# Expert FFN phase (`run_dispatched`): the down-projection output path and its semaphores handled per 128-row half instead of per 256-row slot

A Trainium2 kernel in raw Bass, reviewed for correctness before it was run.

## The reference

~~~python
import numpy as np
import jax
import jax.numpy as jnp
def _softmax(x, axis=-1):
    return jax.nn.softmax(x, axis=axis)
def _gelu(x):
    return jax.nn.gelu(x, approximate=True)
def _silu(x):
    return jax.nn.silu(x)
def _sigmoid(x):
    return jax.nn.sigmoid(x)
def _layernorm(x, axis=-1, eps=1e-05):
    m = jnp.mean(x, axis=axis, keepdims=True)
    v = jnp.var(x, axis=axis, keepdims=True)
    return (x - m) / jnp.sqrt(v + eps)
def _scatter_add(tgt, idx, src, axis=0):
    return tgt.at[idx].add(src)
def _segment_sum(src, seg, n):
    return jax.ops.segment_sum(src, seg, n)
kernel_name = 'mk_hybrid_d1_jaxref_r8_083d00'
def setup_inputs(seed: int=0):
    np.random.seed(seed)
    _w = jnp.asarray
    def _L0_attn_a_setup():
        import jax, jax.numpy as jnp
        import numpy as np
        B, S, E, H, ML = (4, 128, 128, 16, 256)
        HD = E // H
        def _layernorm(x, g, b, eps=1e-05):
            m = x.mean(-1, keepdims=True)
            v = ((x - m) ** 2).mean(-1, keepdims=True)
            return (x - m) * jax.lax.rsqrt(v + eps) * g + b
        def _causal_mask(size, rel_pos):
            flipped = jnp.flip(rel_pos[:, :size], -1)
            neg_inf = jnp.full((rel_pos.shape[0], size), -jnp.inf, rel_pos.dtype)
            padded = jnp.concatenate([flipped, neg_inf], axis=-1)
            idx = jnp.arange(size)[None, :] - jnp.arange(size)[:, None] + size - 1
            return padded[:, idx]
        key = jax.random.key(seed)
        ks = jax.random.split(key, 8)
        s = 0.02
        return {'x': jax.random.normal(ks[0], (B, S, E), dtype=jnp.float32), 'rel_pos': jax.random.normal(ks[1], (H, ML), dtype=jnp.float32), 'in_proj_w': jax.random.normal(ks[2], (3 * E, E), dtype=jnp.float32) * s, 'in_proj_b': jnp.zeros((3 * E,), jnp.float32), 'out_w': jax.random.normal(ks[3], (E, E), dtype=jnp.float32) * s, 'out_b': jnp.zeros((E,), jnp.float32), 'w1': jax.random.normal(ks[4], (4 * E, E), dtype=jnp.float32) * s, 'b1': jnp.zeros((4 * E,), jnp.float32), 'w2': jax.random.normal(ks[5], (E, 4 * E), dtype=jnp.float32) * s, 'b2': jnp.zeros((E,), jnp.float32), 'ln1_g': jnp.ones((E,), jnp.float32), 'ln1_b': jnp.zeros((E,), jnp.float32), 'ln2_g': jnp.ones((E,), jnp.float32), 'ln2_b': jnp.zeros((E,), jnp.float32)}
    _L0_attn_a_in = _L0_attn_a_setup()
    def _L0_attn_b_setup():
        import jax, jax.numpy as jnp
        import numpy as np
        B, T, D, H = (8, 512, 128, 128)
        LN_EPS = 1e-05
        def _log_g(a):
            return jnp.where(a >= 0, jnp.log(jax.nn.relu(a) + 0.5), -jax.nn.softplus(-a))
        def _reference_tuple_inner(x, Wz, bz, Wh, bh, gamma, beta):
            k = jnp.einsum('btd,dh->bth', x, Wz) + bz
            log_coeffs = -jax.nn.softplus(k)
            log_z = -jax.nn.softplus(-k)
            log_tilde_h = _log_g(jnp.einsum('btd,dh->bth', x, Wh) + bh)
            log_values = log_z + log_tilde_h
            a_star = jnp.cumsum(log_coeffs, axis=1)
            log_h = a_star + jax.lax.cumlogsumexp(log_values - a_star, axis=1)
            h = jnp.exp(log_h)
            mean = jnp.mean(h, axis=-1, keepdims=True)
            var = jnp.mean(jnp.square(h - mean), axis=-1, keepdims=True)
            out = (h - mean) * jax.lax.rsqrt(var + LN_EPS) * gamma + beta
            out = out + x
            hidden = h[:, -1]
            return (out, hidden)
        key = jax.random.key(seed)
        ks = jax.random.split(key, 3)
        x = jax.random.normal(ks[0], (B, T, D), dtype=jnp.float32)
        Wz = jax.random.normal(ks[1], (D, H), dtype=jnp.float32) / np.sqrt(D)
        Wh = jax.random.normal(ks[2], (D, H), dtype=jnp.float32) / np.sqrt(D)
        bz = jnp.zeros((H,), dtype=jnp.float32)
        bh = jnp.zeros((H,), dtype=jnp.float32)
        gamma = jnp.ones((H,), dtype=jnp.float32)
        beta = jnp.zeros((H,), dtype=jnp.float32)
        return {'x': x, 'Wz': Wz, 'bz': bz, 'Wh': Wh, 'bh': bh, 'gamma': gamma, 'beta': beta}
    _L0_attn_b_in = _L0_attn_b_setup()
    def _L0_ffn_setup():
        import jax, jax.numpy as jnp
        import numpy as np
        D_MODEL, D_FF, N_EXPERTS, TOP_K = (128, 256, 8, 2)
        B, S = (2, 256)
        key = jax.random.key(seed)
        ks = jax.random.split(key, 6)
        sd = 1.0 / np.sqrt(D_MODEL)
        sf = 1.0 / np.sqrt(D_FF)
        return {'x': jax.random.normal(ks[0], (B, S, D_MODEL), jnp.float32), 'router_w': jax.random.normal(ks[1], (N_EXPERTS, D_MODEL), jnp.float32) * sd, 'gate_w': jax.random.normal(ks[2], (N_EXPERTS, D_MODEL, D_FF), jnp.float32) * sd, 'gate_b': jnp.zeros((N_EXPERTS, D_FF), jnp.float32), 'up_w': jax.random.normal(ks[3], (N_EXPERTS, D_MODEL, D_FF), jnp.float32) * sd, 'up_b': jnp.zeros((N_EXPERTS, D_FF), jnp.float32), 'down_w': jax.random.normal(ks[4], (N_EXPERTS, D_FF, D_MODEL), jnp.float32) * sf, 'down_b': jnp.zeros((N_EXPERTS, D_MODEL), jnp.float32)}
    _L0_ffn_in = _L0_ffn_setup()
    _d = {'L0_attn_a_x': _L0_attn_a_in['x'], 'L0_attn_a_rel_pos': _L0_attn_a_in['rel_pos'], 'L0_attn_a_in_proj_w': _L0_attn_a_in['in_proj_w'], 'L0_attn_a_in_proj_b': _L0_attn_a_in['in_proj_b'], 'L0_attn_a_out_w': _L0_attn_a_in['out_w'], 'L0_attn_a_out_b': _L0_attn_a_in['out_b'], 'L0_attn_a_w1': _L0_attn_a_in['w1'], 'L0_attn_a_b1': _L0_attn_a_in['b1'], 'L0_attn_a_w2': _L0_attn_a_in['w2'], 'L0_attn_a_b2': _L0_attn_a_in['b2'], 'L0_attn_a_ln1_g': _L0_attn_a_in['ln1_g'], 'L0_attn_a_ln1_b': _L0_attn_a_in['ln1_b'], 'L0_attn_a_ln2_g': _L0_attn_a_in['ln2_g'], 'L0_attn_a_ln2_b': _L0_attn_a_in['ln2_b'], 'L0_attn_b_Wz': _L0_attn_b_in['Wz'], 'L0_attn_b_bz': _L0_attn_b_in['bz'], 'L0_attn_b_Wh': _L0_attn_b_in['Wh'], 'L0_attn_b_bh': _L0_attn_b_in['bh'], 'L0_attn_b_gamma': _L0_attn_b_in['gamma'], 'L0_attn_b_beta': _L0_attn_b_in['beta'], 'L0_ffn_router_w': _L0_ffn_in['router_w'], 'L0_ffn_gate_w': _L0_ffn_in['gate_w'], 'L0_ffn_gate_b': _L0_ffn_in['gate_b'], 'L0_ffn_up_w': _L0_ffn_in['up_w'], 'L0_ffn_up_b': _L0_ffn_in['up_b'], 'L0_ffn_down_w': _L0_ffn_in['down_w'], 'L0_ffn_down_b': _L0_ffn_in['down_b']}
    _x0 = _d['L0_attn_a_x']
    _d['L0_attn_a_x'] = jax.random.normal(jax.random.fold_in(jax.random.key(seed), 1), (32, 256, 128), dtype=_x0.dtype)
    del _x0
    return _d
def reference(L0_attn_a_x, L0_attn_a_rel_pos, L0_attn_a_in_proj_w, L0_attn_a_in_proj_b, L0_attn_a_out_w, L0_attn_a_out_b, L0_attn_a_w1, L0_attn_a_b1, L0_attn_a_w2, L0_attn_a_b2, L0_attn_a_ln1_g, L0_attn_a_ln1_b, L0_attn_a_ln2_g, L0_attn_a_ln2_b, L0_attn_b_Wz, L0_attn_b_bz, L0_attn_b_Wh, L0_attn_b_bh, L0_attn_b_gamma, L0_attn_b_beta, L0_ffn_router_w, L0_ffn_gate_w, L0_ffn_gate_b, L0_ffn_up_w, L0_ffn_up_b, L0_ffn_down_w, L0_ffn_down_b):
    def _L0_attn_a_ref(x, rel_pos, in_proj_w, in_proj_b, out_w, out_b, w1, b1, w2, b2, ln1_g, ln1_b, ln2_g, ln2_b):
        import jax, jax.numpy as jnp
        import numpy as np
        B, S, E, H, ML = (4, 128, 128, 16, 256)
        HD = E // H
        def _layernorm(x, g, b, eps=1e-05):
            m = x.mean(-1, keepdims=True)
            v = ((x - m) ** 2).mean(-1, keepdims=True)
            return (x - m) * jax.lax.rsqrt(v + eps) * g + b
        def _causal_mask(size, rel_pos):
            flipped = jnp.flip(rel_pos[:, :size], -1)
            neg_inf = jnp.full((rel_pos.shape[0], size), -jnp.inf, rel_pos.dtype)
            padded = jnp.concatenate([flipped, neg_inf], axis=-1)
            idx = jnp.arange(size)[None, :] - jnp.arange(size)[:, None] + size - 1
            return padded[:, idx]
        b, s, e = x.shape
        xn = _layernorm(x, ln1_g, ln1_b)
        qkv = xn @ in_proj_w.T + in_proj_b
        q, k, v = jnp.split(qkv, 3, axis=-1)
        q = q.reshape(b, s, H, HD).transpose(0, 2, 1, 3)
        k = k.reshape(b, s, H, HD).transpose(0, 2, 1, 3)
        v = v.reshape(b, s, H, HD).transpose(0, 2, 1, 3)
        mask = _causal_mask(s, rel_pos)
        scores = jnp.einsum('bhqd,bhkd->bhqk', q, k) / np.sqrt(HD) + mask[None]
        attn = jax.nn.softmax(scores, axis=-1)
        o = jnp.einsum('bhqk,bhkd->bhqd', attn, v)
        o = o.transpose(0, 2, 1, 3).reshape(b, s, e)
        att_out = o @ out_w.T + out_b
        x = x + att_out
        xm = _layernorm(x, ln2_g, ln2_b)
        mlp = jax.nn.relu(xm @ w1.T + b1) @ w2.T + b2
        return x + mlp
    def _L0_attn_b_ref(x, Wz, bz, Wh, bh, gamma, beta):
        import jax, jax.numpy as jnp
        import numpy as np
        B, T, D, H = (8, 512, 128, 128)
        LN_EPS = 1e-05
        def _log_g(a):
            return jnp.where(a >= 0, jnp.log(jax.nn.relu(a) + 0.5), -jax.nn.softplus(-a))
        def _reference_tuple_inner(x, Wz, bz, Wh, bh, gamma, beta):
            k = jnp.einsum('btd,dh->bth', x, Wz) + bz
            log_coeffs = -jax.nn.softplus(k)
            log_z = -jax.nn.softplus(-k)
            log_tilde_h = _log_g(jnp.einsum('btd,dh->bth', x, Wh) + bh)
            log_values = log_z + log_tilde_h
            a_star = jnp.cumsum(log_coeffs, axis=1)
            log_h = a_star + jax.lax.cumlogsumexp(log_values - a_star, axis=1)
            h = jnp.exp(log_h)
            mean = jnp.mean(h, axis=-1, keepdims=True)
            var = jnp.mean(jnp.square(h - mean), axis=-1, keepdims=True)
            out = (h - mean) * jax.lax.rsqrt(var + LN_EPS) * gamma + beta
            out = out + x
            hidden = h[:, -1]
            return (out, hidden)
        return _reference_tuple_inner(x, Wz, bz, Wh, bh, gamma, beta)[0]
    def _L0_ffn_ref(x, router_w, gate_w, gate_b, up_w, up_b, down_w, down_b):
        import jax, jax.numpy as jnp
        import numpy as np
        D_MODEL, D_FF, N_EXPERTS, TOP_K = (128, 256, 8, 2)
        B, S = (2, 256)
        b, s, d = x.shape
        xf = x.reshape(b * s, d)
        n = xf.shape[0]
        router_logits = xf @ router_w.T
        probs = jax.nn.softmax(router_logits, axis=-1)
        topv, topi = jax.lax.top_k(probs, TOP_K)
        mask = jnp.zeros_like(probs).at[jnp.arange(n)[:, None], topi].set(1.0)
        probs = probs * mask
        probs = probs / (probs.sum(axis=-1, keepdims=True) + 1e-09)
        g = jnp.einsum('nd,edf->nef', xf, gate_w) + gate_b
        u = jnp.einsum('nd,edf->nef', xf, up_w) + up_b
        h = jax.nn.silu(g) * u
        expert_out = jnp.einsum('nef,efd->ned', h, down_w) + down_b
        y = jnp.einsum('ne,ned->nd', probs, expert_out)
        return y.reshape(b, s, d)
    x = L0_attn_a_x
    x = x + _L0_attn_a_ref(_layernorm(x, axis=-1), L0_attn_a_rel_pos, L0_attn_a_in_proj_w, L0_attn_a_in_proj_b, L0_attn_a_out_w, L0_attn_a_out_b, L0_attn_a_w1, L0_attn_a_b1, L0_attn_a_w2, L0_attn_a_b2, L0_attn_a_ln1_g, L0_attn_a_ln1_b, L0_attn_a_ln2_g, L0_attn_a_ln2_b)
    x = x + _L0_ffn_ref(_layernorm(x, axis=-1), L0_ffn_router_w, L0_ffn_gate_w, L0_ffn_gate_b, L0_ffn_up_w, L0_ffn_up_b, L0_ffn_down_w, L0_ffn_down_b)
    x = x + _L0_attn_b_ref(_layernorm(x, axis=-1), L0_attn_b_Wz, L0_attn_b_bz, L0_attn_b_Wh, L0_attn_b_bh, L0_attn_b_gamma, L0_attn_b_beta)
    x = x + _L0_ffn_ref(_layernorm(x, axis=-1), L0_ffn_router_w, L0_ffn_gate_w, L0_ffn_gate_b, L0_ffn_up_w, L0_ffn_up_b, L0_ffn_down_w, L0_ffn_down_b)
    return x
_drawn_inputs = setup_inputs
def setup_inputs(seed=0):
    import zlib
    import numpy as np
    out = dict(_drawn_inputs(seed))
    spreads = {'L0_attn_a_in_proj_b': (0.0, 0.351),
     'L0_attn_a_out_b': (0.0, 0.1),
     'L0_attn_a_b1': (0.0, 0.1),
     'L0_attn_a_b2': (0.0, 0.1),
     'L0_attn_a_ln1_g': (1.0, 0.6),
     'L0_attn_a_ln1_b': (0.0, 0.67),
     'L0_attn_a_ln2_g': (1.0, 0.6),
     'L0_attn_a_ln2_b': (0.0, 0.574),
     'L0_attn_b_bz': (0.0, 0.438),
     'L0_attn_b_bh': (0.0, 0.1),
     'L0_attn_b_gamma': (1.0, 0.2),
     'L0_attn_b_beta': (0.0, 0.1),
     'L0_ffn_gate_b': (0.0, 0.1),
     'L0_ffn_up_b': (0.0, 0.1),
     'L0_ffn_down_b': (0.0, 0.1)}
    factors = {'L0_attn_a_rel_pos': 4.726, 'L0_attn_a_in_proj_w': 3.751}
    for name, (base, spread) in spreads.items():
        noise = np.random.default_rng([zlib.crc32(name.encode()), seed]).standard_normal(out[name].shape)
        drawn = base * np.exp(spread * noise) if base else spread * noise
        out[name] = jnp.asarray(drawn.astype(out[name].dtype))
    for name, factor in factors.items():
        out[name] = (out[name] * factor).astype(out[name].dtype)
    return out
~~~

## The kernel before

This version passed the check below.

Parts that the change does not touch are left out, as marked.

~~~python
import concourse.bass as bass
from concourse import mybir
from contextlib import ExitStack, contextmanager
F32 = mybir.dt.float32
F32R = mybir.dt.float32r
BF16 = mybir.dt.bfloat16
F16 = mybir.dt.float16
I32 = mybir.dt.int32
ALU = mybir.AluOpType
ACT = mybir.ActivationFunctionType
AXX = mybir.AxisListType.X
P = 128
EPS = 1e-5
MASKED = -1.0e30
class Chain:
    def __init__(self, engine, semaphore):
        self.engine, self.semaphore, self.base, self.n = engine, semaphore, 0, 0
    def start(self, base):
        self.base, self.n = base, 0
    def mark(self, instruction):
        self.n += 1
        instruction.then_inc(self.semaphore, 1)
# ... lines 23 to 35 left out
def phase(nc):
    made = []
    def sem(name):
        made.append(nc.alloc_semaphore(name=name))
# ... lines 40 to 60 left out
def build(nc, ins, out):
    s = Shapes(ins["L0_attn_a_x"], ins["L0_attn_a_rel_pos"], ins["L0_attn_a_w1"], ins["L0_ffn_gate_w"])
    assert s.E == P and s.QT == 2 and s.H == 16 and s.HD == 8 and s.NE == 8
    with ExitStack() as kept:
        xres = kept.enter_context(nc.sbuf_tensor("xres", [P, s.TILES, s.E], F32))
        ident = kept.enter_context(nc.sbuf_tensor("ident", [P, P], F32))
        identb = kept.enter_context(nc.sbuf_tensor("identb", [P, P], BF16))
        w = {name: kept.enter_context(nc.sbuf_tensor(name, shape, dt)) for name, shape, dt in (
# ... lines 69 to 72 left out
        shares = [kept.enter_context(nc.sbuf_tensor(f"share{i}", [P, 2, s.TILES], F32)) for i in range(2)]
        slots_dram = nc.dram_tensor("expert_rows", (s.NE * s.CAP + s.NE * s.Q, s.ROW), F32, kind="Internal").ap()
        pads_dram = nc.dram_tensor("pad_rows", (s.NE * s.Q, s.ROW), F32, kind="Internal").ap()
        choice_dram = nc.dram_tensor("choice_rows", (2 * s.N + 2 * s.NE * s.Q, s.E), F32, kind="Internal").ap()
# ... lines 77 to 84 left out
class Dispatch:
    def __init__(self, nc, ctx, s, tag, w, share, depth):
        self.nc, self.s, self.w, self.share, self.last = nc, s, w, share, 0
        def sb(name, shape, dt=F32):
            return ctx.enter_context(nc.sbuf_tensor(tag + name, shape, dt))
        NE = s.NE
# ... lines 91 to 98 left out
    def per_tile(self, x):
        return x.rearrange("p (t a) -> p t a", a=1).broadcast_to([P, 4, self.s.NE])
    def per_expert(self, x, n=4):
        return x.rearrange("p (a e) -> p a e", a=1).broadcast_to([P, n, self.s.NE])
    def then(self, ch, op):
        self.last = ch.mark(op)
# ... lines 105 to 163 left out
    def spread_places(self, ch):
        self.then(ch, self.nc.vector.tensor_tensor(
            self.prod[:].rearrange("p k t e -> p k (t e)"), self.hot[:].rearrange("p k t e -> p k (t e)"),
            self.pos[:].rearrange("p (a t) e -> p a (t e)", a=1).broadcast_to([P, 2, 4 * self.s.NE]), ALU.mult))
    def sum_places(self, ch):
        ch.wait(self.last)
        self.then(ch, self.nc.vector.reduce_sum(self.index_f[:], self.prod[:], AXX))
    def labels(self, ring):
        E = self.s.E
# ... lines 173 to 180 left out
def slot_tables(nc, ctx, s, tag, w):
    def sb(name, shape, dt=F32):
        return ctx.enter_context(nc.sbuf_tensor(tag + name, shape, dt))
    NE, ST, V = s.NE, s.SLOTS, nc.vector
    count, tiles_i, tiles_f = sb("t_count", [P, NE]), sb("t_tiles_i", [P, NE], I32), sb("t_tiles_f", [P, NE])
    ends, unit, ge = sb("t_ends", [P, NE]), sb("t_unit", [P, NE]), sb("t_ge", [1, ST, NE])
    ex_f, st_f, ex_w, ex_h = sb("t_ex", [1, ST]), sb("t_st", [1, ST]), sb("t_ex_w", [1, ST // 4]), sb("t_ex_h", [1, ST // 4])
    def per_slot(x):
        return x.rearrange("p (t a) -> p t a", a=1).broadcast_to([1, ST, NE])
    def across(x):
        return x.rearrange("p (a e) -> p a e", a=1).broadcast_to([1, ST, NE])
    def make(ch):
        tilesf = w["tilesf"][:]
# ... lines 194 to 209 left out
        fours = ex_f[:].rearrange("p (b u) -> p b u", u=4)
        ch.step(V.tensor_tensor(fours, fours, w["bits"][:].rearrange("p (a u) -> p a u", a=1).broadcast_to([1, ST // 4, 4]), ALU.mult))
        ch.step(V.reduce_sum(ex_w[:], fours, AXX))
        ch.step(V.tensor_copy(ex_h[:], ex_w[:]))
        ch.step(V.scalar_tensor_tensor(ex_w[:, 0:ST // 4 - 1], ex_h[:, 1:ST // 4], float(NE ** 4), ex_h[:, 0:ST // 4 - 1],
                                       ALU.mult, ALU.add))
        return V.tensor_copy(w["expert"][:], ex_w[:])
    return make
def attention(nc, ctx, s, ins, xres, ident, identb, w, share, slots_dram, pads_dram):
    H, HD, FF, B = s.H, s.HD, s.FF, s.B
    LANE = 32
    PAIRS = H // 2
    SLOTS = LANE // HD
    VW = 32
    RING = 3
    QUADS = H // 4
    BK = 3 * P
    ON_PE = ()
    ON_DVE = tuple(j for j in range(PAIRS) if j not in ON_PE)
    def sb(name, shape, dt=F32):
        return ctx.enter_context(nc.sbuf_tensor(name, shape, dt))
    def sem(name):
        return ctx.enter_context(nc.semaphore(name))
# ... lines 233 to 238 left out
    DEPTH = 8
# ... lines 240 to 258 left out
    with ExitStack() as c2:
        def sb2(name, shape, dt=F32):
            return c2.enter_context(nc.sbuf_tensor(name, shape, dt))
        def sem2(name):
            return c2.enter_context(nc.semaphore(name))
# ... lines 264 to 277 left out
        pw = [c2.enter_context(nc.psum_tensor(f"pw{i}", [P, 512], F32)) for i in range(4)]
        scratch = nc.dram_tensor("rel_padded", (H, 3 * P), F32, kind="Internal").ap()
        hankel = bass.AP(tensor=scratch.tensor, offset=0, ap=[[1, P], [3 * P, H], [1, 2 * P]])
        loaded = sem2("weights_loaded")
        rel_in, rel_out, rel_tab = sem2("rel_loaded"), sem2("rel_stored"), sem2("hankel_loaded")
# ... lines 283 to 287 left out
        NLOADS = 17
        def col(name):
            return ins[name].rearrange("(p a) -> p a", a=1)
        def row(name):
            t = ins[name]
            return bass.AP(tensor=t.tensor, offset=t.offset, ap=[[0, P], [1, t.shape[0]]])
        inb_dram = ins["L0_attn_a_in_proj_b"]
        def spread_col(c):
            return bass.AP(tensor=inb_dram.tensor, offset=inb_dram.offset + c * s.E,
                           ap=[[HD, 4], [1, HD], [4 * HD, 4], [1, 1]])
        with nc.Block() as block:
# ... lines 299 to 317 left out
            def _(act):
# ... lines 319 to 335 left out
                act.wait_ge(loaded, 16 * (len(loads) + 2))
                assert len(loads) + 2 == NLOADS + 1
                for j in range(PAIRS):
                    act.wait_ge(taken, 3 + j + 1)
# ... lines 340 to 487 left out
    dT = sb("dT", [P, 2 * P])
    hT = sb("hT", [P, FF // P, 2 * P])
    score_banks = ctx.enter_context(nc.psum_tensor("score_banks", [P, 2, 512], F32))
    max_banks = ctx.enter_context(nc.psum_tensor("max_banks", [P, 2, 512], F32))
    bankTW = ctx.enter_context(nc.psum_tensor("bankTW", [P, 2, 512], F32))
    bankO = ctx.enter_context(nc.psum_tensor("bankO", [P, 2, 512], F32))
# ... lines 494 to 512 left out
    FIRST, FULL = -3, 10
    T_USES = {"xmT": 2, "up": 2, "ot": 1, "row": 4, "oT": 1, "max": -1, "project": -3}
    W_USES = {"project": -2, "up": 2, "ot": 1, "router": 4, "norm": -3, "rank": 7, "att": 1, "down": 2}
    def exists(c):
        return 0 <= c < B
    def uses_of(order, b):
        return [u for u, at in order.items() if exists(b - at) and (u != "rank" or (b - at) % 2 == 1)]
    def use(order, name, c):
        b = c + order[name]
# ... lines 522 to 526 left out
    BODIES = range(FIRST, B + FULL)
    OFF_PE = tuple(j for j in range(PAIRS) if j not in ON_PE)
# ... lines 529 to 537 left out
    def group(c):
        return c // 2 if exists(c) and c % 2 == 1 else None
    UPPER, LOWER = ((0, 1), (0, 2)), (2, 1)
    COPIES = 2 * 3 + 1
# ... lines 542 to 545 left out
    def tiles(b):
        return xres[:, bass.ds(2 * b, 2), :]
    def tile(b, t):
        return xres[:, bass.ds(2 * b + t, 1), :].rearrange("p a e -> p (a e)")
    with nc.Block() as block:
        @block.tensor
        def _(pe):
# ... lines 553 to 641 left out
            def weigh(c, n, g):
                if not exists(c):
                    return
                if g == 0:
                    pe.wait_ge(W_free, useW("project", c) + 1)
                if g % 2 == 0 and some(2 * c - 1 + g // 2):
                    pe.wait_ge(O_taken, 2 * c - 1 + g // 2)
                wait_exp(pe, c, 2 * g + 1)
# ... lines 650 to 721 left out
            def mlp_down(c, t):
# ... lines 723 to 727 left out
                for f in range(FF // P):
                    last = nc.tensor.matmul(bankW(t * P, (t + 1) * P), hT[:, f, t * P:(t + 1) * P], w2[:, f, :],
                                            start=(f == 0), stop=(f == FF // P - 1))
                if t == 1:
# ... lines 732 to 796 left out
        def _(dve):
# ... lines 798 to 860 left out
            def normalise(c):
# ... lines 862 to 867 left out
                for t, free in ((0, T_free), (1, W_free)):
                    nc.vector.tensor_tensor(onrm[:, t, :].rearrange("p (h d) -> p h d", d=HD), turned[:, t * H:(t + 1) * H, 0:HD],
                                            rden[:, t * H:(t + 1) * H, :].broadcast_to([P, H, HD]), ALU.mult).then_inc(free, 1)
            def second_norm(c, n):
                if not exists(c):
# ... lines 873 to 1054 left out
        def _(act):
# ... lines 1056 to 1085 left out
            def exponentials(c, j):
                if not exists(c):
                    return
                if j % 2 == 0 and some(4 * c + j // 2 - 1):
                    act.wait_ge(weighed, 4 * c + j // 2 - 1)
                if j in ON_PE:
# ... lines 1092 to 1096 left out
            def take_O(c, half):
                if not exists(c):
                    return
                if half == 0 and some(c):
                    act.wait_ge(W_full, useW("ot", c - 1) + 1)
                act.wait_ge(weighed, 4 * c + 2 * half + 2)
# ... lines 1103 to 1111 left out
            def take_up_0(c):
# ... lines 1113 to 1115 left out
                for f in range(2):
                    last = nc.scalar.activation(hT[:, f, :], bankW(f * 2 * P, (f + 1) * 2 * P), ACT.Relu,
                                                bias=b1[:, f:f + 1])
                last.then_inc(W_free, 1)
            def take_up_1(c):
# ... lines 1121 to 1123 left out
                for f in range(2):
                    last = nc.scalar.activation(hT[:, 2 + f, :], bankT(f * 2 * P, (f + 1) * 2 * P), ACT.Relu,
                                                bias=b1[:, 2 + f:3 + f])
                last.then_inc(T_free, 1)
# ... lines 1128 to 1139 left out
            def take_logits(c):
                if not exists(c):
                    return
                act.wait_ge(W_full, useW("router", c) + 1)
                if c % 2 == 0 and c >= 2:
                    act.wait_ge(d_compared, c // 2)
                nc.scalar.copy(d.logits[:, c % 2 * 2:c % 2 * 2 + 2, :].rearrange("p t e -> p (t e)"),
# ... lines 1147 to 1211 left out
        def _(pool):
# ... lines 1213 to 1300 left out
                if m is None:
                    return
                pool.wait_ge(scattered[0][m % 2], 64 * (m // 2 + 1))
                d.relabel(2 * m % DEPTH, m).then_inc(d_relabelled, 1)
            def scatter(c, k, t):
                m = group(c)
                if m is None:
                    return
                if k == 0:
                    pool.wait_ge(d_placed, m + 1)
                else:
                    pool.wait_ge(d_relabelled, m + 1)
                pool.indirect_dma_start(
                    slots_dram, bass.IndirectOffsetOnAxis(ap=d.index[:, m % 2, k, t:t + 1], axis=0),
                    d.rows[:, (2 * m + t // 2) % DEPTH, t % 2, :], None).then_inc(scattered[k][m % 2], 16)
            def body(b, n):
                after, before = (n + 1) % RING, (n - 1) % RING
                relabel(b - 9)
                scatter(b - 8, 0, 0)
                scatter(b - 9, 1, 0)
                roots(b + 3, n)
                norm_apply(b + 3, n)
                row_root(b - 3)
                second_root(b - 1)
                second_apply(b - 1)
                row_apply(b - 3)
                scatter(b - 8, 0, 1)
                scatter(b - 9, 1, 1)
                scatter(b - 8, 0, 2)
                scatter(b - 9, 1, 2)
                biased_input(b - 1)
                normed(b, n)
                normed_input(b + 2, before)
                residuals(b - 1)
                scatter(b - 8, 0, 3)
                scatter(b - 9, 1, 3)
            for b in BODIES:
                body(b, b % RING)
            for k in range(2):
                for g in range(2):
                    pool.wait_ge(scattered[k][g], 16 * B)
def expert_weights(nc, ctx, s, ins, ident, w, slots_dram, pads_dram):
    NE, EF, E = s.NE, s.EF, s.E
    NF = EF // P
    def sb(name, shape, dt=F32):
        return ctx.enter_context(nc.sbuf_tensor(name, shape, dt))
    w["gate_up"] = sb("gate_up_w", [P, NE, 2 * EF])
    w["bias"] = sb("gate_up_bias", [P, NE, 2 * NF])
    w["down"], w["downb"] = sb("down_w", [P, NE, NF, E]), sb("down_b", [P, NE, E])
    with ExitStack() as c2:
        def sb2(name, shape, dt=F32):
            return c2.enter_context(nc.sbuf_tensor(name, shape, dt))
        def sem2(name):
            return c2.enter_context(nc.semaphore(name))
        raw = w["gate_up"]
        braw = sb2("bias_raw", [NE, 2 * EF])
        turned = c2.enter_context(nc.psum_tensor("bias_columns", [P, 512], F32))
        loaded, small, bias_full, tabled, padded = (
            sem2("experts_loaded"), sem2("biases_loaded"), sem2("bias_full"), sem2("tables_made"), sem2("rows_padded"))
        chain = sem2("experts_vector_steps")
        downb = ins["L0_ffn_down_b"]
        tables = slot_tables(nc, c2, s, "first_", w)
        with nc.Block() as block:
            @block.sync
            def _(sp):
                sp.dma_start(raw[:, :, 0:EF], ins["L0_ffn_gate_w"].rearrange("e d f -> d e f")).then_inc(loaded, 16)
                sp.dma_start(raw[:, :, EF:2 * EF], ins["L0_ffn_up_w"].rearrange("e d f -> d e f")).then_inc(loaded, 16)
                sp.dma_start(braw[:, 0:EF], ins["L0_ffn_gate_b"]).then_inc(small, 16)
                sp.dma_start(braw[:, EF:2 * EF], ins["L0_ffn_up_b"]).then_inc(small, 16)
                sp.dma_start(w["downb"][:], bass.AP(tensor=downb.tensor, offset=downb.offset,
                                                    ap=[[0, P], [E, NE], [1, E]])).then_inc(loaded, 16)
                sp.dma_start(w["down"][:], ins["L0_ffn_down_w"].rearrange("e (c p) d -> p e c d", p=P)).then_inc(loaded, 16)
                sp.wait_ge(tabled, 1)
                pad_rows(sp, s, w, slots_dram, pads_dram, range(NE), padded)
                sp.wait_ge(padded, 16 * NE)
            @block.tensor
            def _(pe):
                pe.wait_ge(small, 32)
                for k in range(2 * NF):
                    last = nc.tensor.transpose(turned[:, k * NE:(k + 1) * NE], braw[:, k * P:(k + 1) * P], ident[0:NE, 0:NE])
                last.then_inc(bias_full, 1)
            @block.vector
            def _(dve):
                ch = Chain(dve, chain)
                tables(ch).then_inc(tabled, 1)
                dve.wait_ge(bias_full, 1)
                ch.mark(nc.vector.tensor_copy(w["bias"][:], turned[:, 0:2 * NF * NE].rearrange("p (k e) -> p e k", e=NE)))
                dve.wait_ge(loaded, 64)
                ch.wait(ch.base + ch.n)
def pad_rows(engine, s, w, slots_dram, pads_dram, experts, padded):
    for e in experts:
        first = engine.value_load(w["pad_at"][0:1, e:e + 1], min_val=0, max_val=s.NE * s.CAP - s.Q)
        engine.dma_start(slots_dram[bass.ds(first, s.Q), :], pads_dram[e * s.Q:(e + 1) * s.Q, :]).then_inc(padded, 16)
def run_dispatched(nc, s, tag, ident, w, slots_dram, choice_dram):
    NE, EF, E, ST = s.NE, s.EF, s.E, s.SLOTS
    NF = EF // P
    G = 8
    expert = w["expert"]
    assert ST % 8 == 0 and NE == 8 and NF == 2
    with phase(nc) as (ctx, new_sem):
        def sb(name, shape, dt=F32):
            return ctx.enter_context(nc.sbuf_tensor(tag + name, shape, dt))
        def sem(name):
            return new_sem(tag + name)
        def pb(name, n):
            return [ctx.enter_context(nc.psum_tensor(f"{tag}{name}{i}", [P, 512], F32)) for i in range(n)]
        xg = sb("xg", [P, G, 2, s.ROW])
        xT, wgu = sb("xT", [P, 2, 2 * P]), sb("wgu", [P, 2, 2 * EF])
        act_ = sb("silu", [P, 2, 2 * P])
        biases = sb("biases", [P, 4, 2 * NF])
        hT = sb("hT", [P, 4, NF, 2 * P])
        yo = sb("yo", [P, 4, 2, E])
        bx, bgu, by = pb("bx", 2), pb("bgu", 4), pb("by", 2)
        arrived = [sem(f"rows_arrived{i}") for i in range(G)]
        stored = [sem(f"rows_stored{i}") for i in range(4)]
        xT_full, xT_done, gu_full, silu_done, hid_done, y_full, y_done, b_ready, w_ready = (
            sem("xT_full"), sem("xT_done"), sem("gu_full"), sem("silu_done"), sem("hid_done"),
            sem("y_full"), sem("y_done"), sem("biases_ready"), sem("weights_ready"))
        def experts_around(engine, i):
            k = max(i // 4 - 1, 0)
            word = engine.value_load(expert[0:1, k:k + 1], min_val=0, max_val=NE ** 8 - 1)
            return lambda j: (word >> (3 * (j - 4 * k))) & (NE - 1)
        with nc.Block() as block:
            @block.gpsimd
            def _(pool):
                for i in range(ST):
                    pool.wait_ge(y_done, i + 1)
                    for t in range(2):
                        pool.indirect_dma_start(
                            choice_dram, bass.IndirectOffsetOnAxis(ap=xg[:, i % G, t, E:E + 1].bitcast(I32), axis=0),
                            yo[:, i % 4, t, :], None,
                        ).then_inc(stored[i % 4], 16)
                for q in range(4):
                    pool.wait_ge(stored[q], 32 * ST // 4)
            @block.tensor
            def _(pe):
                def transpose_x(i):
                    pe.wait_ge(arrived[i % G], 16 * (i // G + 1))
                    if i >= 2:
                        pe.wait_ge(xT_done, i - 1)
                    for t in range(2):
                        last = nc.tensor.transpose(bx[i % 2][:, t * P:(t + 1) * P], xg[:, i % G, t, 0:E], ident[:])
                    last.then_inc(xT_full, 1)
                def gate_up(i):
                    pe.wait_ge(w_ready, i + 1)
                    pe.wait_ge(xT_done, i + 1)
                    for f in range(NF):
                        if i >= 2:
                            pe.wait_ge(hid_done, i * NF + (f + 1 - 2 * NF))
                        for k in range(2):
                            at = slice(k * EF + f * P, k * EF + (f + 1) * P)
                            dst = bgu[i % 2 * NF + f][:, k * 2 * P:(k + 1) * 2 * P]
                            last = nc.tensor.matmul(dst, wgu[:, i % 2, at], xT[:, i % 2, :], start=True, stop=True)
                        last.then_inc(gu_full, 1)
                def down(i, e):
                    pe.wait_ge(hid_done, i * NF + NF)
                    if i >= 2:
                        pe.wait_ge(y_done, i - 1)
                    for t in range(2):
                        for f in range(NF):
                            last = nc.tensor.matmul(by[i % 2][:, t * E:(t + 1) * E], hT[:, i % 4, f, t * P:(t + 1) * P],
                                                    w["down"][:, bass.ds(e, 1), f, :].rearrange("p a d -> p (a d)"),
                                                    start=(f == 0), stop=(f == NF - 1))
                    last.then_inc(y_full, 1)
                for i in range(ST):
                    if i % 4 == 0:
                        e = experts_around(pe, i)
                    transpose_x(i)
                    if i >= 3:
                        down(i - 3, e(i - 3))
                    if i >= 1:
                        gate_up(i - 1)
                down(ST - 3, e(ST - 3))
                gate_up(ST - 1)
                down(ST - 2, e(ST - 2))
                down(ST - 1, e(ST - 1))
            @block.scalar
            def _(act):
                def take_weights(i, e):
                    if i >= 2:
                        act.wait_ge(gu_full, i * NF - 2)
                    nc.scalar.copy(wgu[:, i % 2, :], w["gate_up"][:, bass.ds(e, 1), :].rearrange("p a f -> p (a f)")).then_inc(w_ready, 1)
                def take_x(i):
                    act.wait_ge(xT_full, i + 1)
                    nc.scalar.copy(xT[:, i % 2, :], bx[i % 2][:, 0:2 * P]).then_inc(xT_done, 1)
                def silu(i):
                    act.wait_ge(b_ready, i + 1)
                    for f in range(NF):
                        act.wait_ge(gu_full, i * NF + f + 1)
                        if i >= 1:
                            act.wait_ge(hid_done, i * NF + (f + 1 - NF))
                        nc.scalar.activation(act_[:, f, :], bgu[i % 2 * NF + f][:, 0:2 * P], ACT.Silu,
                                             bias=biases[:, i % 4, f:f + 1]).then_inc(silu_done, 1)
                for i in range(ST):
                    if i % 4 == 0:
                        e = experts_around(act, i)
                    take_weights(i, e(i))
                    take_x(i)
                    if i >= 1:
                        silu(i - 1)
                silu(ST - 1)
            @block.vector
            def _(dve):
                def take_biases(i, e):
                    if i >= 4:
                        dve.wait_ge(hid_done, i * NF + (NF - 4 * NF))
                    nc.vector.tensor_copy(biases[:, i % 4, :], w["bias"][:, bass.ds(e, 1), :].rearrange("p a f -> p (a f)")
                                          ).then_inc(b_ready, 1)
                def hidden(i):
                    if i >= 4:
                        dve.wait_ge(y_full, i - 3)
                    for f in range(NF):
                        dve.wait_ge(silu_done, i * NF + f + 1)
                        nc.vector.scalar_tensor_tensor(hT[:, i % 4, f, :], bgu[i % 2 * NF + f][:, 2 * P:4 * P],
                                                       biases[:, i % 4, NF + f:NF + f + 1], act_[:, f, :], ALU.add, ALU.mult
                                                       ).then_inc(hid_done, 1)
                def take_y(i, e):
                    dve.wait_ge(y_full, i + 1)
                    if i >= 4:
                        dve.wait_ge(stored[i % 4], 32 * (i // 4))
                    nc.vector.tensor_tensor(yo[:, i % 4, :, :], by[i % 2][:, 0:2 * E].rearrange("p (t d) -> p t d", d=E),
                                            w["downb"][:, bass.ds(e, 1), :].broadcast_to([P, 2, E]), ALU.add).then_inc(y_done, 1)
                for i in range(ST):
                    if i % 4 == 0:
                        e = experts_around(dve, i)
                    take_biases(i, e(i))
                    if i >= 3:
                        take_y(i - 3, e(i - 3))
                    if i >= 1:
                        hidden(i - 1)
                take_y(ST - 3, e(ST - 3))
                hidden(ST - 1)
                take_y(ST - 2, e(ST - 2))
                take_y(ST - 1, e(ST - 1))
            @block.sync
            def _(sp):
                for i in range(ST):
                    if i >= G:
                        sp.wait_ge(xT_full, i - G + 1)
                        sp.wait_ge(stored[i % 4], 32 * (i // 4 - 1))
                    first = sp.value_load(w["table"][0:1, i:i + 1], min_val=0, max_val=s.NE * s.CAP + (s.NE - 1) * s.Q)
                    sp.dma_start(xg[:, i % G, :, :].rearrange("p t c -> p (t c)"),
                                 slots_dram[bass.ds(first, s.Q), :].rearrange("(p t) c -> p (t c)", p=P)
                                 ).then_inc(arrived[i % G], 16)
def combine(nc, s, xres, share, choice_dram, out):
    E, TILES, N = s.E, s.TILES, s.N
    C, U = 4, 4
    CHUNKS = TILES // C
    with phase(nc) as (ctx, sem):
        rows = ctx.enter_context(nc.sbuf_tensor("c_rows", [P, U, 2, C, E], F32))
        loaded = [sem(f"c_loaded{i}") for i in range(U)]
        half, added, sent = sem("c_half"), sem("c_added"), sem("c_sent")
        out_tiles = out.rearrange("b (t p) e -> p (b t) e", p=P)
        def rows_of(k, c):
            return choice_dram[k * N:(k + 1) * N, :].rearrange("(t p) e -> p t e", p=P)[:, bass.ds(c * C, C), :]
        with nc.Block() as block:
            @block.sync
            def _(sp):
                def load(c, q):
                    for k in range(2):
                        sp.dma_start(rows[:, q, k, :, :], rows_of(k, c)).then_inc(loaded[q], 16)
                for q in range(U):
                    load(q, q)
                with sp.Fori(1, CHUNKS // U) as it:
                    for q in range(U):
                        sp.wait_ge(added, it * U + q - U + 1)
                        load(it * U + q, q)
            @block.vector
            def _(dve):
                with dve.Fori(0, CHUNKS // U) as it:
                    for q in range(U):
                        c = it * U + q
                        dve.wait_ge(loaded[q], it * 32 + 32)
                        for k in range(2):
                            if k == 1:
                                dve.wait_ge(half, c + 1)
                            for t in range(C):
                                x = xres[:, bass.ds(c * C + t, 1), :].rearrange("p a e -> p (a e)")
                                last = nc.vector.scalar_tensor_tensor(x, rows[:, q, k, t, :], share[:, k, bass.ds(c * C + t, 1)], x,
                                                                      ALU.mult, ALU.add)
                            last.then_inc((half, added)[k], 1)
            @block.scalar
            def _(act):
                with act.Fori(0, CHUNKS) as c:
                    act.wait_ge(added, c + 1)
                    act.dma_start(out_tiles[:, bass.ds(c * C, C), :], xres[:, bass.ds(c * C, C), :]).then_inc(sent, 16)
                act.wait_ge(sent, 16 * CHUNKS)
def recurrence(nc, s, ins, xres, ident, w, shares, slots_dram, pads_dram, choice_dram):
    E, B, S, NE = s.E, s.B, s.S, s.NE
    share = shares[0]
    DEPTH = 8
    with phase(nc) as (ctx, sem):
        def sb(name, shape, dt=F32):
            return ctx.enter_context(nc.sbuf_tensor(name, shape, dt))
        rows = sb("z_rows", [P, 2, 2, 2, E])
        arrived = [sem(f"z_arrived{i}") for i in range(4)]
        first_added, added = sem("z_first_added"), sem("z_added")
        wz, wh = sb("wz", [P, E]), sb("wh", [P, E])
        cols = sb("z_cols", [P, 3])
        gamma, beta = sb("gamma", [P, 2, E]), sb("beta", [P, 2, E])
        half = sb("z_half", [P, 6])
        stats, mv = sb("z_stats", [P, 2, 6, 6]), sb("z_mv", [P, 2, 6, 2])
        arg, rs = sb("z_arg", [P, 2, 6]), sb("z_rs", [P, 2, 6])
        shift, dT = sb("z_shift", [P, 2, 6]), sb("z_dT", [P, 2 * P])
        d = Dispatch(nc, ctx, s, "z_", w, shares[1], DEPTH)
        tables = slot_tables(nc, ctx, s, "second_", w)
        xl = sb("z_xl", [P, 2, 2, E])
        xT = sb("z_xT", [P, 2, 2 * P])
        keep, z, sg = sb("z_keep", [P, 2, S]), sb("z_gate", [P, 2, S]), sb("z_sig", [P, 2, S])
        relu, val, hs = sb("z_relu", [P, 2, S]), sb("z_val", [P, S]), sb("z_h", [P, 2, S])
        nh = sb("z_nh", [P, 2, E])
        bx = [ctx.enter_context(nc.psum_tensor(f"zx{i}", [P, 512], F32)) for i in range(2)]
        bk = [ctx.enter_context(nc.psum_tensor(f"zk{i}", [P, 512], F32)) for i in range(2)]
        bh = [ctx.enter_context(nc.psum_tensor(f"zh{i}", [P, 512], F32)) for i in range(2)]
        bd = ctx.enter_context(nc.psum_tensor("d_bx", [P, 512], F32))
        br = ctx.enter_context(nc.psum_tensor("d_logits_bank", [P, 512], F32))
        ranks = br[:, 64:64 + 5 * NE]
        loaded, setup = sem("z_loaded"), sem("z_setup")
        zn, out_normed = sb("z_zn", [P, 2, 2, E]), sem("z_outputs_normed")
        shifted, d_normed, d_x_full, d_x_taken, d_logits_full, d_logits_taken = (
            sem("d_shifted"), sem("d_normed"), sem("d_xT_full"), sem("d_xT_taken"), sem("d_logits_full"), sem("d_logits_taken"))
        d_compared, d_exped, d_chosen, d_ranked, d_placed, d_relabelled = (
            sem("d_compared"), sem("d_exped"), sem("d_chosen"), sem("d_ranked"), sem("d_placed"), sem("d_relabelled"))
        moved, tabled, padded = sem("d_base_moved"), sem("d_tabled"), sem("d_padded")
        scattered = [[sem(f"d_scattered{k}_{g}") for g in range(2)] for k in range(2)]
        ready, rooted, normed, x_full, x_taken, k_full = (sem("z_arg_ready"), sem("z_rooted"), sem("z_normed"),
                                                          sem("z_xT_full"), sem("z_xT_taken"), sem("z_k_full"))
        gates, scanned, h_full, done = (sem("z_gates"), sem("z_scanned"), sem("z_h_full"),
                                               sem("z_done"))
        chain, gchain = sem("z_vector_steps"), sem("z_gpsimd_steps")
        def col(name):
            return ins[name].rearrange("(p a) -> p a", a=1)
        def row(name):
            t = ins[name]
            return bass.AP(tensor=t.tensor, offset=t.offset, ap=[[0, P], [1, E]])
        with nc.Block() as block:
            @block.sync
# ... lines 1638 to 1658 left out
        LAST = B + 6
# ... lines 1660 to 1667 left out
        def chosen_in(i):
            return (i - 5) // 2 if i % 2 == 1 and 5 <= i <= B + 3 else None
        def placed_in(i):
            return (i - 6) // 2 if i % 2 == 0 and 6 <= i <= B + 4 else None
        with nc.Block() as block:
            @block.vector
# ... lines 1674 to 1769 left out
            def _(pool):
                ch = Chain(pool, gchain)
                def scatter(m, k):
# ... lines 1773 to 1778 left out
                    for t in range(4):
                        pool.indirect_dma_start(
                            slots_dram, bass.IndirectOffsetOnAxis(ap=d.index[:, m % 2, k, t:t + 1], axis=0),
                            d.rows[:, (2 * m + t // 2) % DEPTH, t % 2, :], None).then_inc(scattered[k][m % 2], 16)
                for i in range(LAST):
                    q = i % 2
                    if i <= B + 2:
# ... lines 1786 to 1788 left out
                        nc.gpsimd.tensor_tensor(rs[:, q, :], arg[:, q, :], half[:], ALU.pow).then_inc(rooted, 1)
                    if i >= 7 and q == 1:
                        scatter((i - 7) // 2, 1)
                    if placed_in(i) is not None:
# ... lines 1793 to 1850 left out
            def _(act):
# ... lines 1852 to 1869 left out
                def take_logits(b):
                    act.wait_ge(d_logits_full, b + 1)
                    if b % 2 == 0 and b >= 2:
                        act.wait_ge(d_compared, b // 2)
                    at = 2 * (b % 2)
# ... lines 1875 to 1931 left out
_INS = ["L0_attn_a_x", "L0_attn_a_rel_pos", "L0_attn_a_in_proj_w", "L0_attn_a_in_proj_b", "L0_attn_a_out_w",
# ... lines 1933 to 1936 left out
def kernel(**inputs):
# ... lines 1938 to 1943 left out
    for name in _INS:
        a = _np.ascontiguousarray(inputs[name])
        arrays[f"in_{name}"] = a
        args[name] = nc.dram_tensor(f"in_{name}", a.shape, _mybir.dt.from_np(a.dtype), kind="ExternalInput").ap()
    shape = inputs["L0_attn_a_x"].shape
    out = nc.dram_tensor("out", shape, _mybir.dt.float32, kind="ExternalOutput").ap()
# ... lines 1950 to 1953 left out
~~~

## The change

Each dispatched slot holds 256 rows, and the down projection produces them as two 128-row halves. The change signals `y_full` after each half, lets the Vector engine add the down bias to that half at once, and signals `y_done` per half, so the Pool engine can start scattering the first half sooner. The Vector engine's work is interleaved as half of `take_y` followed by one `hidden` chunk, which shortens the wait before the next down projection. An assertion pins the two-half layout with `s.Q == 2 * P`.

~~~diff
--- before.py
+++ after.py
@@ -1395,9 +1395,9 @@
     NE, EF, E, ST = s.NE, s.EF, s.E, s.SLOTS
     NF = EF // P
     G = 8
     expert = w["expert"]
-    assert ST % 8 == 0 and NE == 8 and NF == 2
+    assert ST % 8 == 0 and NE == 8 and NF == 2 and s.Q == 2 * P
     with phase(nc) as (ctx, new_sem):
         def sb(name, shape, dt=F32):
             return ctx.enter_context(nc.sbuf_tensor(tag + name, shape, dt))
         def sem(name):
@@ -1423,10 +1423,10 @@
         with nc.Block() as block:
             @block.gpsimd
             def _(pool):
                 for i in range(ST):
-                    pool.wait_ge(y_done, i + 1)
                     for t in range(2):
+                        pool.wait_ge(y_done, 2 * i + t + 1)
                         pool.indirect_dma_start(
                             choice_dram, bass.IndirectOffsetOnAxis(ap=xg[:, i % G, t, E:E + 1].bitcast(I32), axis=0),
                             yo[:, i % 4, t, :], None,
                         ).then_inc(stored[i % 4], 16)
@@ -1454,15 +1454,15 @@
                         last.then_inc(gu_full, 1)
                 def down(i, e):
                     pe.wait_ge(hid_done, i * NF + NF)
                     if i >= 2:
-                        pe.wait_ge(y_done, i - 1)
+                        pe.wait_ge(y_done, 2 * i - 2)
                     for t in range(2):
                         for f in range(NF):
                             last = nc.tensor.matmul(by[i % 2][:, t * E:(t + 1) * E], hT[:, i % 4, f, t * P:(t + 1) * P],
                                                     w["down"][:, bass.ds(e, 1), f, :].rearrange("p a d -> p (a d)"),
                                                     start=(f == 0), stop=(f == NF - 1))
-                    last.then_inc(y_full, 1)
+                        last.then_inc(y_full, 1)
                 for i in range(ST):
                     if i % 4 == 0:
                         e = experts_around(pe, i)
                     transpose_x(i)
@@ -1505,34 +1505,36 @@
                     if i >= 4:
                         dve.wait_ge(hid_done, i * NF + (NF - 4 * NF))
                     nc.vector.tensor_copy(biases[:, i % 4, :], w["bias"][:, bass.ds(e, 1), :].rearrange("p a f -> p (a f)")
                                           ).then_inc(b_ready, 1)
-                def hidden(i):
+                def hidden(i, f):
                     if i >= 4:
-                        dve.wait_ge(y_full, i - 3)
-                    for f in range(NF):
-                        dve.wait_ge(silu_done, i * NF + f + 1)
-                        nc.vector.scalar_tensor_tensor(hT[:, i % 4, f, :], bgu[i % 2 * NF + f][:, 2 * P:4 * P],
-                                                       biases[:, i % 4, NF + f:NF + f + 1], act_[:, f, :], ALU.add, ALU.mult
-                                                       ).then_inc(hid_done, 1)
-                def take_y(i, e):
-                    dve.wait_ge(y_full, i + 1)
+                        dve.wait_ge(y_full, 2 * i - 6)
+                    dve.wait_ge(silu_done, i * NF + f + 1)
+                    nc.vector.scalar_tensor_tensor(hT[:, i % 4, f, :], bgu[i % 2 * NF + f][:, 2 * P:4 * P],
+                                                   biases[:, i % 4, NF + f:NF + f + 1], act_[:, f, :], ALU.add, ALU.mult
+                                                   ).then_inc(hid_done, 1)
+                def take_y(i, t, e):
+                    dve.wait_ge(y_full, 2 * i + t + 1)
                     if i >= 4:
                         dve.wait_ge(stored[i % 4], 32 * (i // 4))
-                    nc.vector.tensor_tensor(yo[:, i % 4, :, :], by[i % 2][:, 0:2 * E].rearrange("p (t d) -> p t d", d=E),
-                                            w["downb"][:, bass.ds(e, 1), :].broadcast_to([P, 2, E]), ALU.add).then_inc(y_done, 1)
+                    nc.vector.tensor_tensor(yo[:, i % 4, t, :], by[i % 2][:, t * E:(t + 1) * E],
+                                            w["downb"][:, bass.ds(e, 1), :].rearrange("p a d -> p (a d)"), ALU.add).then_inc(y_done, 1)
                 for i in range(ST):
                     if i % 4 == 0:
                         e = experts_around(dve, i)
                     take_biases(i, e(i))
-                    if i >= 3:
-                        take_y(i - 3, e(i - 3))
-                    if i >= 1:
-                        hidden(i - 1)
-                take_y(ST - 3, e(ST - 3))
-                hidden(ST - 1)
-                take_y(ST - 2, e(ST - 2))
-                take_y(ST - 1, e(ST - 1))
+                    for h in range(2):
+                        if i >= 3:
+                            take_y(i - 3, h, e(i - 3))
+                        if i >= 1:
+                            hidden(i - 1, h)
+                for h in range(2):
+                    take_y(ST - 3, h, e(ST - 3))
+                    hidden(ST - 1, h)
+                for i in (ST - 2, ST - 1):
+                    for t in range(2):
+                        take_y(i, t, e(i))
             @block.sync
             def _(sp):
                 for i in range(ST):
                     if i >= G:
~~~

## The check

The check is the build for the chip, then a run in the instruction-level simulator with its race detector on. The run must end, and the outputs must be finite and agree with the reference within bounds. The ways it can end:

A. it passes
B. a data race: two accesses to the same memory (SBUF, PSUM or DRAM) that nothing orders, a PSUM bank conflict among them
C. a semaphore race: a wait that different increments can meet, or an increment or clear that is not ordered with a wait and can change what the wait sees
D. deadlock or hang: instructions wait on each other for ever, whether the build finds the cycle, the simulator stops, or the run times out
E. NaN or inf turns up in an output or on the way
F. wrong values: finite, but they differ from the reference by more than the check allows
G. a read of memory that was never written or still holds another tile's data, or an access out of bounds
H. the build refuses the kernel: no space, an operand or instruction that the hardware rules do not allow, or a check of the builder such as low-precision accumulation
I. the chip stops the program with an error

## The review, before the run

**PSUM banks `by[0..1]` (highest risk).** `pb` makes each one `[P, 512]` F32, which is 2 KiB per partition and so exactly one bank. Both halves of a slot live in that bank: t=0 in columns 0..127, t=1 in columns 128..255, on all 128 partitions.

Before the change, `last.then_inc(y_full, 1)` stood after the t loop, so the Vector engine opened the bank only once PE had finished with it. Now the increment is inside the loop, and `take_y` waits for `2 * i + t + 1`.

Take slot i=4, bank `by[0]`. PE issues the two t=0 matmuls and `y_full` reaches 9. It then goes straight on to the two t=1 matmuls into `by[0][:, 128:256]`, with no wait between. `take_y(4, 0, ...)` needs `y_full >= 9`, so it may read `by[0][:, 0:128]` during those writes. The `stored` wait in front of it concerns slot 0 and orders nothing here.

PE's only wait on `y_done`, a back edge from DVE on this bank, is `pe.wait_ge(y_done, 2 * i - 2)` at the head of `down`. It covers slot i-2, not the other half of slot i.

The bytes are disjoint, but bank and quadrants are the same. The Trainium skill's PSUM page says a TensorE write and a VectorE read of one bank and quadrant at the same time is a collision even at disjoint columns, and that the hardware does not arbitrate.

The overlap is not merely theoretical. In the tail, `take_y(ST - 1, 0, ...)` can sit on its wait after earlier work is finished. The t=0 increment then releases it just as PE begins the t=1 pair.

The t=1 `start=True` also clears written-bits over the whole bank. It leaves the data alone, and the earlier version read t=0 after that same clear, so values are not the issue.

**Other PSUM banks.** `bx` is signalled once after both transposes. `bgu` is signalled after both k, ACT reads it first, and DVE follows through `silu_done`. PE returns only after `hid_done`. All are exclusive per bank, which is what `by` has lost.

**Counts.**
- `y_full`: two per slot. `hidden` waits `2 * i - 6` = 2(i-4)+2, the full `down(i-4)` before `hT[:, i % 4]` is rewritten. Correct.
- `y_done`: two per slot. `down(i)` waits `2 * i - 2` = 2(i-2)+2. Pool waits `2 * i + t + 1`. Correct.
- `stored[i % 4]`: still 32 per slot. Slot i's first scatter needs `take_y(i, 0)`, which already saw `32 * (i // 4)`. The repeated wait at t=1 cannot be met by a wrong increment.
- `hid_done`, `silu_done` and `b_ready`: same number and order as before.

**Deadlock.** In trip i, `take_y(i-3, 0)` needs `down(i-3)`, whose hidden values were made in trip i-2. `hidden(i-1, h)` needs `gate_up(i-1)`, which PE issues after `down(i-3)`. Neither PE step needs a DVE step from trip i. The tail has the same shape. No cycle.

**SBUF reuse.** `yo[:, i % 4, t, :]` is rewritten only after both scatters of slot i-4. `xg` is reloaded only after `xT_full` and slot i-8's `stored`. `biases` and `act_` keep their guards.

**Shapes and indices.** `by` slice, `yo` slice and rearranged `downb` are all `[P, E]`, and the dynamic slice has the form already used for `w["down"]`. The last `e` covers slots ST-8 to ST-1, so `e(ST - 1)` uses field 7. The arithmetic is the same sum per element.

**Least trust:** `last.then_inc(y_full, 1)` inside the t loop, paired with `dve.wait_ge(y_full, 2 * i + t + 1)`. The remaining doubt is whether the detector judges PSUM by bank or by bytes.

A 0.17, B 0.74, C 0.02, D 0.02, E 0.01, F 0.01, G 0.01, H 0.01, I 0.01.

Forecast: B.

## The result

The version failed with a data race.

~~~text
PsumBankConflict: PSUM bank conflict (core 0): DVE READ(first_by0) and the earlier PE WRITE(first_by0) both use PSUM bank 6, partitions 0-31, and nothing orders them: the earlier instruction is PE instruction #6213 and engine DVE is only synchronized with PE instructions through #6211. Two engines may not access one 2048-byte PSUM bank within the same 32-partition quadrant at the same time, reads included and whether or not their bytes overlap (here partitions 0-127 on PE and 0-127 on DVE): the bank is one single-ported RAM per partition and the hardware does not arbitrate. On trn2 the NEFF runs to completion and NRT reports TRAINIUM_NC_ERROR_TYPE_PSUM_COLLISION (NRT_EXEC_COMPLETED_WITH_ERR, code 1004), a colliding read can return corrupted data and a colliding Activation or DVE write is mostly dropped; measured for every pairing of a PE write, an Activation read or write and a DVE read or write in one block, clean across quadrants and across banks. Order the two with a semaphore wait, or put them on different banks. (neuron-cc's scheduler fences such pairs, in a pass concourse does not run; Tile serializes the accesses to each PSUM bank.)
Prior Instruction I-16627 :  PE Matmult out=[dt.float32@first_by0_set+128:[[512, 128], [1, 128]]] in=[dt.float32@down_w_set:R[PE_tmp_16623][[2048, 128], [1, 128]], dt.float32@first_hT_set+384:[[2048, 128], [1, 128]]] start_tensor_calc=False stop_tensor_calc=True tile_size=(128, 128) tile_position=(0, 0)  update:S[first_y_full]++1
Current Instruction I-20906 : DVE TensorTensor out=[dt.float32@first_yo_set:[[1024, 128], [1, 128]]] in=[dt.float32@first_by0_set:[[512, 128], [1, 128]], dt.float32@down_b_set:R[DVE_tmp_20911][[1024, 128], [1, 128]]] op=AluOpType.add  update:S[first_y_done]++1
~~~

## The repair

A later version passed the same check. Against the failing version:

~~~diff
--- before.py
+++ after.py
@@ -1455,19 +1455,19 @@
                 def down(i, e):
                     pe.wait_ge(hid_done, i * NF + NF)
                     if i >= 2:
                         pe.wait_ge(y_done, 2 * i - 2)
                     for t in range(2):
                         for f in range(NF):
                             last = nc.tensor.matmul(by[i % 2][:, t * E:(t + 1) * E], hT[:, i % 4, f, t * P:(t + 1) * P],
                                                     w["down"][:, bass.ds(e, 1), f, :].rearrange("p a d -> p (a d)"),
                                                     start=(f == 0), stop=(f == NF - 1))
-                        last.then_inc(y_full, 1)
+                    last.then_inc(y_full, 1)
                 for i in range(ST):
                     if i % 4 == 0:
                         e = experts_around(pe, i)
                     transpose_x(i)
                     if i >= 3:
                         down(i - 3, e(i - 3))
                     if i >= 1:
                         gate_up(i - 1)
                 down(ST - 3, e(ST - 3))
@@ -1502,25 +1502,25 @@
             @block.vector
             def _(dve):
                 def take_biases(i, e):
                     if i >= 4:
                         dve.wait_ge(hid_done, i * NF + (NF - 4 * NF))
                     nc.vector.tensor_copy(biases[:, i % 4, :], w["bias"][:, bass.ds(e, 1), :].rearrange("p a f -> p (a f)")
                                           ).then_inc(b_ready, 1)
                 def hidden(i, f):
                     if i >= 4:
-                        dve.wait_ge(y_full, 2 * i - 6)
+                        dve.wait_ge(y_full, i - 3)
                     dve.wait_ge(silu_done, i * NF + f + 1)
                     nc.vector.scalar_tensor_tensor(hT[:, i % 4, f, :], bgu[i % 2 * NF + f][:, 2 * P:4 * P],
                                                    biases[:, i % 4, NF + f:NF + f + 1], act_[:, f, :], ALU.add, ALU.mult
                                                    ).then_inc(hid_done, 1)
                 def take_y(i, t, e):
-                    dve.wait_ge(y_full, 2 * i + t + 1)
+                    dve.wait_ge(y_full, i + 1)
                     if i >= 4:
                         dve.wait_ge(stored[i % 4], 32 * (i // 4))
                     nc.vector.tensor_tensor(yo[:, i % 4, t, :], by[i % 2][:, t * E:(t + 1) * E],
                                             w["downb"][:, bass.ds(e, 1), :].rearrange("p a d -> p (a d)"), ALU.add).then_inc(y_done, 1)
                 for i in range(ST):
                     if i % 4 == 0:
                         e = experts_around(dve, i)
                     take_biases(i, e(i))
                     for h in range(2):
~~~

## Which parts matter

Each of these was run through the same check:

- only the part of the repair at lines 1464 to 1464 (from `last.then_inc(y_full, 1)`) of the failing version: deadlocked ("DeadlockException: Deadlock detected! / simulate(): machine quiescent with 8 timeline(s) still parked — deadlock: /   core 0 I-16006: parked on SemWait { wait: SyncWait { sync_type: semaphore, id: 178, ant_name: Some("first_y_done"), wait_mode: sem_ge_imm, wait_value: Some(4), wait_reg: None }, receive_overhead_ns: 8 }")
- only the part of the repair at lines 1511 to 1511 (from `dve.wait_ge(y_full, 2 * i - 6)`) of the failing version: failed with a data race, as before
- only the part of the repair at lines 1517 to 1517 (from `dve.wait_ge(y_full, 2 * i + t + 1)`) of the failing version: failed with a data race, as before
- the repair without its part at lines 1464 to 1464 (from `last.then_inc(y_full, 1)`) of the failing version: failed with a data race, as before
- the repair without its part at lines 1511 to 1511 (from `dve.wait_ge(y_full, 2 * i - 6)`) of the failing version: deadlocked ("DeadlockException: Deadlock detected! / simulate(): machine quiescent with 6 timeline(s) still parked — deadlock: /   core 0 I-16038: parked on SemWait { wait: SyncWait { sync_type: semaphore, id: 178, ant_name: Some("first_y_done"), wait_mode: sem_ge_imm, wait_value: Some(12), wait_reg: None }, receive_overhead_ns: 8 }")
- the repair without its part at lines 1517 to 1517 (from `dve.wait_ge(y_full, 2 * i + t + 1)`) of the failing version: deadlocked ("DeadlockException: Deadlock detected! / simulate(): machine quiescent with 8 timeline(s) still parked — deadlock: /   core 0 I-16006: parked on SemWait { wait: SyncWait { sync_type: semaphore, id: 178, ant_name: Some("first_y_done"), wait_mode: sem_ge_imm, wait_value: Some(4), wait_reg: None }, receive_overhead_ns: 8 }")

## Why

**The fault.** `by[i % 2]` is one PSUM bank: `[P, 512]` F32 is 2048 bytes per partition. Both halves of a slot's down projection land in it, t=0 in columns 0..127 and t=1 in columns 128..255, on all 128 partitions. The change put `last.then_inc(y_full, 1)` inside the t loop and made the reader wait for `2 * i + t + 1`.

The order for a slot i is as follows.

1. PE finishes the two t=0 matmuls and `y_full` becomes 2i+1.
2. PE goes on to the two t=1 matmuls in the same bank, with no wait between.
3. `take_y(i, 0, ...)` is released by `y_full >= 2i+1` and reads `by[i % 2][:, 0:128]`.

Nothing orders steps 2 and 3. `pe.wait_ge(y_done, 2 * i - 2)` covers slots up to i-2 only.

**The message fits.** The PE write goes to `first_by0_set+128` from `first_hT_set+384`. In `hT` the offset is 512(i % 4) + 256f + 128t, so 384 means i % 4 = 0, f=1, t=1. The DVE instruction writes `first_yo_set` at offset 0, so i % 4 = 0 and t=0. DVE is synchronized through #6211 and the conflict is with #6213. A gap of two fits the two t=1 matmuls after the one that signalled t=0. Which multiple of four i was is not shown.

**The repair.** Moving `last.then_inc(y_full, 1)` out of the t loop removes the race. DVE is released only after all four matmuls of the slot. PE next writes that bank in `down(i + 2)`, which waits for `y_done >= 2i+2`, that is, both reads. The bank has one user at a time again, so this is a cure. The price is that the first half no longer leaves PSUM early.

The other two lines only follow the new count of one per slot. Either alone, or both without the moved increment, raced as before. Leaving either out deadlocked.

- **`2 * i + t + 1` kept.** In DVE code order, `take_y(1, 1, ...)` comes before `hidden(3, 1)`. It needs `y_full >= 4`, but slots 0 to 2 give 3. In PE code order, `down(3)` first waits for `hid_done >= 8`, then writes, then gives the fourth `y_full`. The eighth `hid_done` comes from `hidden(3, 1)`. So DVE waits for PE and PE for DVE. `y_done` stops at 3.
- **`2 * i - 6` kept.** In DVE code order, `hidden(7, 0)` waits for `y_full >= 8` before it gives its `hid_done`. In PE code order, `down(7)` waits for `hid_done >= 16` before it gives the eighth `y_full`. Each waits for the other. `y_done` stops at 11.

The waits printed, `first_y_done` at 4 and at 12, fit Pool's `2 * i + t + 1` for slot 1, t=1 and slot 5, t=1. They also equal the `2 * i - 2` of `down(3)` and `down(7)`, but by the code PE stops one wait earlier, on `hid_done`. So the printed waiter is most likely Pool, a bystander. The message does not name the engine.

**No part in the fault.** The per-half `y_done`, the per-half scatter, the interleaving of `take_y` with `hidden` and the assertion all stay in the passing version.

**Not settled.** Giving each half its own bank would also separate the two engines, but `bx`, `bgu` and `by` already take 2 + 4 + 2 = 8 banks, the whole PSUM. That variant is not run.

## On a chip

Yes, it can do harm: the Trainium skill's PSUM page reports that a PE write and a VectorE read of one bank and quadrant at the same time raise `PSUM_COLLISION`, even at disjoint columns, and that colliding readers mostly get wrong data while the run still ends with status 1004. In the code the t=1 matmuls follow directly on the increment that releases the read, so overlap is possible, but no run on a chip is shown.

## The review in hindsight

The forecast was right in letter and in place. The deciding step was to count the halves into one bank ("Both halves of a slot live in that bank") and then look for an edge from DVE back to PE within the slot: "It covers slot i-2, not the other half of slot i."

The review also checked disjoint bytes against the bank and quadrant rule instead of taking them as safe. It left open "whether the detector judges PSUM by bank or by bytes"; the message closes that with "whether or not their bytes overlap".

Its counts hold up: `y_full` at two per slot agreed with every wait, and the deadlocks in the partial repairs appear only where that agreement is broken. No real flaw shows.

## What to carry to other kernels

When a completion signal is split so that a consumer can start on part of a result, ask which PSUM bank the remaining writes go to. Disjoint columns are not enough: two engines need an order, or a different bank or quadrant. When the number of increments per trip changes, recompute every wait on that semaphore, since here either `y_full` wait left at two per slot after the increment was moved led to a deadlock.
